# A change to a kernel

A Trainium2 kernel in raw Bass. Each change is traced through the code before it is run; then its result is given, and at the end why.

## The kernel

This version passes the check below. Parts that the changes do not touch are left out, as marked.

~~~python
from contextlib import ExitStack
import numpy as np
import concourse.bass as bass
from concourse import mybir
from concourse.alu_op_type import AluOpType as ALU
ACT = mybir.ActivationFunctionType
F32 = mybir.dt.float32
BF16 = mybir.dt.bfloat16
I32 = mybir.dt.int32
U16 = mybir.dt.uint16
X_AXIS = mybir.AxisListType.X
P = 128
N, D = 1354, 64
T = -(-N // P)
NP = T * P
LAST = N - (T - 1) * P
H = 8
DH = H * D
EPS = 1e-5
CHUNKS = [(c, min(512, N - c)) for c in range(0, N, 512)]
PADDED = [(c, min(512, NP - c)) for c in range(0, NP, 512)]
HALF = N // 2
GROUPS = [(0, 4), (4, 8), (8, T)]
W0 = 3 * D + 1
W2 = D + 1
W3 = D + 3
STAGES = 5
TA = 7
def rows_of(t):
    return LAST if t == T - 1 else P
def graph_kernel(nc, x, adj, fc_w, fc_b, attn_w, attn_b, Qw, Qb, Kw, Kb, Vw, Vb, a, Pw, Pb, W, a3, out):
    with ExitStack() as ctx:
        def sb(name, shape, dt=F32):
            return ctx.enter_context(nc.sbuf_tensor(name, shape, dt))
        def sem(name):
            return ctx.enter_context(nc.semaphore(name))
        AT = sb("AT", [P, T, NP], BF16)
        Z = sb("Z", [P, T, N])
        Zflat = Z[:, :, :].rearrange("p t n -> p (t n)")
# ... lines 40 to 46 stand in the diff
        CEN = sb("CEN", [P, T, D])
        SQ = sb("SQ", [P, T, D])
        STAT = sb("STAT", [P, 8, T])
        XT = sb("XT", [W2, NP])
        NUMT = sb("NUMT", [W2, NP])
        TERMS = sb("TERMS", [P, N], BF16)
# ... lines 53 to 57 left out
        VST = [sb(f"VST{i}", [P, T, W2]) for i in range(2)]
        B0 = sb("B0", [P, T, H])
        NEGC = sb("NEGC", [P, H])
        AB = Z[0:4 * H, T - 1, :]
        R1 = Z[0:4 * H, T - 2, :]
        MID = Z[0:4 * H, T - 3, :].bitcast(BF16)[:, 0:N]
        WH = sb("WH", [P, T, W3])
        IDF = sb("IDF", [P, P])
        IDB = sb("IDB", [P, P], BF16)
        ONES = sb("ONES", [P, P])
        QS, KS = ROW0[0][0:W2, 0:DH], ROW0[0][0:W2, DH:2 * DH]
        VS = ROW0[1][0:W2, 0:DH]
        QKT = ROW0[1][:, DH:DH + 8 * W2].rearrange("p (c d) -> p c d", d=W2)
        VWT = VST[0][0:D, 0:H, :]
# ... lines 72 to 78 stand in the diff
        WA3 = sb("WA3", [D, 2])
        FREP = sb("FREP", [D, P])
        FC1 = sb("FC1", [W2, D])
# ... lines 82 to 86 left out
        PBB = sb("PBB", [P, D])
        SC = sb("SC", [P, 3, T])
        WROW = sb("WROW", [P, T])
        MX = sb("MX", [4 * H, 4])
        MXR = sb("MXR", [4 * H, P])
        G2 = sb("G2", [P, 3, 2 * H])
# ... lines 93 to 100 stand in the diff
        PS = ctx.enter_context(nc.psum_tensor("PS", [P, 8, 512], F32))
        PSflat = PS[:, :, :].rearrange("p b n -> p (b n)")
        PSN = PSflat[:, 0:3072].rearrange("p (t n) -> p t n", n=256)
        PSTR = PSflat[:, 3072:4096].bitcast(BF16)
        ACC = PSflat[:, 0:N]
        ZP = PSflat[:, 1536:1536 + N]
        MISC = PSflat[:, 3072:4096]
        def two_banks(bank, width):
            return (PS[:, bank, 0:TA * width].rearrange("p (t n) -> p t n", n=width),
# ... lines 110 to 116 stand in the diff
        consts, x_pad, idents, an_pads = sem("consts"), sem("x_pad"), sem("idents"), sem("an_pads")
        terms_set, sel_step, lhs_set, b1_in = sem("terms_set"), sem("sel_step"), sem("lhs_set"), sem("b1_in")
        hi_ready, mid_ready, lo_ready, r1_ready = sem("hi_ready"), sem("mid_ready"), sem("lo_ready"), sem("r1_ready")
        x0t_mm, x0t_sb, wts_mm, wts_sb = sem("x0t_mm"), sem("x0t_sb"), sem("wts_mm"), sem("wts_sb")
        fold_mm, fold_sb, hid_mm = sem("fold_mm"), sem("fold_sb"), sem("hid_mm")
        score_dif, score_exp = sem("score_dif"), sem("score_exp")
        xs_ready, an_ready, at_mm, at_lo, at_hi = sem("xs_ready"), sem("an_ready"), sem("at_mm"), sem("at_lo"), sem("at_hi")
        sum0_mm, sum1_mm = sem("sum0_mm"), sem("sum1_mm")
# ... lines 125 to 136 stand in the diff
        waits_done = sem("waits_done")
        p3_ready, acc3_mm, acc3_sb, num3_mm = sem("p3_ready"), sem("acc3_mm"), sem("acc3_sb"), sem("num3_mm")
        elu_in, elu_exp, out_done = sem("elu_in"), sem("elu_exp"), sem("out_done")
        block = ctx.enter_context(nc.Block())
        @block.sync
        def _(sp):
            sp.wait_ge(x_pad, 1)
            sp.dma_start(X[0][:, 0:T - 1, :], x[0:(T - 1) * P, :].rearrange("(t p) d -> p t d", p=P)).then_inc(x_in, 16)
            sp.dma_start(X[0][0:LAST, T - 1, :], x[(T - 1) * P:N, :]).then_inc(x_in, 16)
            for t in range(T):
                if t >= STAGES:
                    sp.wait_ge(an_ready, t - STAGES + 1)
                sp.dma_start(STAGE[0:rows_of(t), t % STAGES, :], adj[t * P:t * P + rows_of(t), :]).then_inc(adj_in[t], 16)
            sp.wait_ge(lhs_set, H)
            for n, (c, w) in enumerate(CHUNKS):
# ... lines 152 to 161 stand in the diff
            def alone(ins, signal):
                count[signal.name] = count.get(signal.name, 0) + 1
                ins.then_inc(signal, 1)
                pool.wait_ge(signal, count[signal.name])
            alone(nc.gpsimd.memset(X[0][:, T - 1, :], 0.0), x_pad)
# ... lines 167 to 174 left out
            for dst, weight, bias in ((QS, Qw, Qb), (KS, Kw, Kb), (VS, Vw, Vb)):
                pool.dma_start(dst[0:D, :], weight).then_inc(w_in, 16)
                pool.dma_start(dst[D:W2, :], bias.unsqueeze(0)).then_inc(w_in, 16)
# ... lines 178 to 181 left out
                pool.dma_start(AW[:, :, k, :], a[k].rearrange("(c p) h -> p c h", p=P)).then_inc(w_in, 16)
            pool.dma_start(PBB[:, :], Pb.partition_broadcast(P)).then_inc(pb_in, 16)
# ... lines 184 to 205 stand in the diff
            act.dma_start(FC1[D:W2, :], fc_b.unsqueeze(0)).then_inc(wb_in, 16)
            act.dma_start(FC2[:, :], fc_w[D:2 * D, :]).then_inc(wb_in, 16)
# ... lines 208 to 210 left out
            nc.scalar.activation(XT[0:D, :], PSflat[0:D, 0:NP], ACT.Copy).then_inc(x0t_sb, 1)
# ... lines 212 to 226 left out
            nc.scalar.activation(AT[:, 8:T, (T - 1) * P:NP], PSTR[:, 8 * P:T * P].rearrange("p (j i) -> p j i", i=P), ACT.Copy).then_inc(at_hi, 1)
# ... lines 228 to 231 left out
            for half in range(2):
                ins = nc.scalar.activation(VWT[:, 4 * half:4 * half + 4, :], PS[0:D, half, 0:4 * W2].rearrange("p (h d) -> p h d", d=W2), ACT.Copy)
            ins.then_inc(wts_sb, 1)
            act.wait_ge(fold_mm, 1)
            nc.scalar.activation(W32[:, :], PS[0:W2, 3, 0:4 * H], ACT.Copy)
# ... lines 237 to 261 stand in the diff
                if reused:
                    act.wait_ge(p_used, (h - 1) * T + t + 1)
                act.sem_inc(waits_done, 1)
                nc.scalar.activation(Z[:, t, :], ROW0[par][:, :], ACT.Identity, bias=B0[:, t, bass.ds(h, 1)]).then_inc(z0_ready, 1)
            def exp(h, t):
                act.wait_ge(leaky_ready, h * T + t + 1)
                act.sem_inc(waits_done, 1)
                nc.scalar.activation(Z[:, t, :], Z[:, t, :], ACT.Exp, bias=NEGC[:, bass.ds(h, 1)]).then_inc(p_ready, 1)
# ... lines 270 to 273 left out
            def head(h, par, first, last):
                for t in range(T):
# ... lines 276 to 283 left out
                    elif not first:
                        exp(h - 1, T - 2 + t)
                    if t == 1 and not first:
                        val_copy(h, par)
# ... lines 288 to 298 stand in the diff
                head(2 * pair + 2, 0, False, False)
            head(H - 1, 1, False, True)
# ... lines 301 to 321 stand in the diff
            chain = sem("dve_chain")
            def link(ins):
                done[0] += 1
                ins.then_inc(chain, 1)
                dve.wait_ge(chain, done[0])
            def wide(ap, n):
                return ap.unsqueeze(2).to_broadcast([P, n, D])
            def thirds(src, dst, lo, hi):
                link(nc.vector.tensor_copy(dst[:, lo:hi, 0:D], src[:, lo:hi, :]))
# ... lines 331 to 351 stand in the diff
            dve.wait_ge(x0t_sb, 1)
            nc.vector.tensor_scalar(X1R[:, :], ONES[0:D, :], XT[0:D, 1:2], None, ALU.mult).then_inc(x1_rows, 1)
            dve.wait_ge(hid_mm, 1)
            link(nc.vector.tensor_copy(NEIGH[:, :], PS[:, 5, 0:D]))
            link(nc.vector.tensor_tensor(CEN[:, :, :], PSflat[:, 3 * 512:3 * 512 + T * D].rearrange("p (t d) -> p t d", d=D), NEIGH[:, :].unsqueeze(1).to_broadcast([P, T, D]), ALU.add))
            link(nc.vector.scalar_tensor_tensor(SQ[:, :, :], CEN[:, :, :], 0.01, CEN[:, :, :], ALU.mult, ALU.max))
            dve.wait_ge(atw_in, 32)
            link(nc.vector.tensor_tensor(CEN[:, :, :], SQ[:, :, :], ATW[:, :].unsqueeze(1).to_broadcast([P, T, D]), ALU.mult))
            link(nc.vector.tensor_reduce(SC[:, 1, :], CEN[:, :, :], X_AXIS, ALU.add))
# ... lines 361 to 367 stand in the diff
                link(nc.vector.tensor_tensor(RDEN[:, lo:hi], PSN[:, lo:hi, W0 - 1], WROW[:, lo:hi], ALU.mult))
# ... lines 369 to 418 stand in the diff
                dve.sem_inc(tiles_picked, 1)
                nc.vector.copy_predicated(Z[:, t, :], AT[:, t, 0:N].bitcast(U16), ZP).then_inc(z_ready, 1)
            def leaky(h, t):
                dve.wait_ge(z_ready, h * T + t + 1)
                nc.vector.scalar_tensor_tensor(Z[:, t, :], Z[:, t, :], 0.2, Z[:, t, :], ALU.mult, ALU.max).then_inc(leaky_ready, 1)
            def normalise_head(h, first):
                dve.wait_ge(num_mm, h + 1)
# ... lines 426 to 435 stand in the diff
                    if t > 0:
                        leaky(h, t - 1)
                    elif nth > 0:
                        leaky(h - 1, T - 1)
                    if t == 5 and nth > 0:
                        normalise_head(h - 1, nth == 1)
            head(0, 0)
            head(1, 1)
# ... lines 444 to 485 stand in the diff
            pe.wait_ge(idents, 3)
            pe.wait_ge(x_in, 32)
            for t in range(T):
                ins = tr(PSflat[0:D, t * P:(t + 1) * P], X[0][:, t, :], IDF[:, :])
            ins.then_inc(x0t_mm, 1)
            pe.wait_ge(x0t_sb, 1)
            pe.wait_ge(wb_in, 3 * 16)
            pe.wait_ge(consts, 1)
# ... lines 494 to 502 left out
            def sums(it, width, signal):
                xs = XS[0] if width == W0 else XS[1]
                for j in range(T):
                    ins = mm(PSN[:, bass.ds(it, 1), 0:width].rearrange("p a n -> p (a n)"),
                             AT[:, j, bass.ds(it * P, P)], xs[:, j, 0:width], start=j == 0, stop=j == T - 1)
                ins.then_inc(signal, 1)
# ... lines 509 to 535 left out
            for h in range(H):
                ins = mm(PS[0:W2, 6, h * D:(h + 1) * D], VWT[:, h, :], PWS[:, h, :], start=True, stop=True)
            ins.then_inc(fold_mm, 1)
            pe.wait_ge(fold_sb, 1)
            pe.wait_ge(x_ready, len(GROUPS))
# ... lines 541 to 579 stand in the diff
                             TERMS[:, c:c + w], start=True, stop=True)
                ins.then_inc(z1_mm, 1)
            def weigh(h, t, par, first):
                k = rows_of(t)
                if t == 0:
                    pe.wait_ge(val_sb, h + 1)
                pe.wait_ge(p_ready, h * T + t + 1)
                for n, (c, w) in enumerate(CHUNKS):
                    if t == 0 and not first:
                        pe.wait_ge(acc_sb, 3 * (h - 1) + n + 1)
                    ins = mm(ACC[0:W2, c:c + w], VST[par][0:k, t, :], Z[0:k, t, c:c + w], start=t == 0, stop=t == T - 1)
                    if t == T - 1:
                        ins.then_inc(acc_mm, 1)
                    if n == len(CHUNKS) - 1 and t < T - 1:
                        ins.then_inc(p_used, 1)
                if t == T - 1:
                    pe.sem_inc(p_used, 1)
            def sums_back(h):
                pe.wait_ge(acc_sb, 3 * h + 3)
                for t in range(T):
                    ins = tr(v_block(t), NUMT[:, t * P:(t + 1) * P], IDF[0:W2, 0:W2])
                ins.then_inc(num_mm, 1)
            def head(h, par, first, last):
                for t in range(T):
                    pe.wait_ge(z_ready, h * T + t + 1)
                    if t < T - 1:
# ... lines 606 to 664 stand in the diff
                for c, w in CHUNKS:
# ... lines 666 to 675 stand in the diff
    import concourse.bacc as _bacc
    from concourse.bass_utils import run_bass_kernel_spmd as _run
    nc = _bacc.Bacc("TRN2", target_bir_lowering=False, num_devices=1)
    arrays, args = {}, []
    for name in _INS:
        arr = np.ascontiguousarray(inputs[name])
        arrays[f"in_{name}_dram"] = arr
        args.append(nc.dram_tensor(f"in_{name}_dram", arr.shape, mybir.dt.from_np(arr.dtype), kind="ExternalInput").ap())
    args.append(nc.dram_tensor("out_dram", (N, D), F32, kind="ExternalOutput").ap())
# ... lines 685 to 687 left out
~~~

## The check

Each version is built for the chip and then run in the instruction-level simulator with its race detector on. The run must end, and the outputs must be finite and agree with the reference within bounds. A version can fail by a data race, a semaphore race, a deadlock, NaN or inf, wrong values, a read of memory that it has not written, or a refusal by the build. The simulator fills memory that was never written with NaN and refuses most reads of bytes that still belong to an earlier tile.

## Change 1, to the kernel above

~~~diff
--- before.py
+++ after.py
@@ -40,7 +40,8 @@
         AN_WORDS = T * NP // 2
         AN = Zflat[:, 0:AN_WORDS].bitcast(BF16).rearrange("p (t n) -> p t n", t=T)
         STAGE = Zflat[:, AN_WORDS:AN_WORDS + STAGES * N].bitcast(I32).rearrange("p (s n) -> p s n", s=STAGES)
-        X = [sb(f"X{i}", [P, T, D]) for i in range(4)]
+        X = [sb(f"X{i}", [P, T, D]) for i in range(3)]
+        X.append(X[0])
         XS = [sb(f"XS{i}", [P, T, W0], BF16) for i in range(2)]
         RES = sb("RES", [P, T, D])
         Y = sb("Y", [P, T, D])
@@ -72,7 +73,8 @@
         PWS = VST[1][0:D, 0:H, 0:D]
         AW = sb("AW", [P, 8, 2, H])
         W32 = sb("W32", [W2, 4 * H])
-        VP = sb("VP", [W2, H, W2])
+        VP = sb("VP", [W2, DH])
+        VALL = sb("VALL", [P, T, DH])
         W3S = sb("W3S", [W2, W3])
         A3 = sb("A3", [D, 2])
         WT = sb("WT", [D, D])
@@ -93,8 +95,9 @@
         RDEN = sb("RDEN", [P, T])
         NRM = sb("NRM", [P, T, D])
         MX3 = sb("MX3", [P, 3])
-        MX3T = sb("MX3T", [3, P + 1])
-        C3 = sb("C3", [P, 5])
+        MX3T = sb("MX3T", [2, P + 1])
+        NEG3 = sb("NEG3", [P, 2])
+        C3 = sb("C3", [P, 2])
         R3 = ROW0[0]
         S3 = sb("S3", [P, T])
         V3 = sb("V3", [P, T])
@@ -110,7 +113,9 @@
                     PS[:, bank + 1, 0:(T - TA) * width].rearrange("p (t n) -> p t n", n=width),
                     lambda t: PS[:, bank + t // TA, t % TA * width:t % TA * width + width])
         VA, VB, v_block = two_banks(6, W2)
-        WHA, WHB, wh_block = two_banks(3, W3)
+        def group_bank(bank, n, width):
+            tiles = GROUPS[n][1] - GROUPS[n][0]
+            return PS[:, bank + n, 0:tiles * width].rearrange("p (t n) -> p t n", n=width)
         x_in, w_in, wb_in = sem("x_in"), sem("w_in"), sem("wb_in")
         adj_in = [sem(f"adj_in{t}") for t in range(T)]
         w3_zero = sem("w3_zero")
@@ -125,12 +130,13 @@
         var_ready, rstd_ready, x_ready = sem("var_ready"), sem("rstd_ready"), sem("x_ready")
         xt_mm, xt_sb = sem("xt_mm"), sem("xt_sb")
         ab_mm, ab_sb = sem("ab_mm"), sem("ab_sb")
-        b0_mm, mxr_ready, max_mm, guards = sem("b0_mm"), sem("mxr_ready"), sem("max_mm"), sem("guards")
-        row_mm, row_sb, val_mm, val_sb = sem("row_mm"), sem("row_sb"), sem("val_mm"), sem("val_sb")
+        b0_mm, b0_sb, mxr_ready, max_mm, guards = sem("b0_mm"), sem("b0_sb"), sem("mxr_ready"), sem("max_mm"), sem("guards")
+        row_mm, row_sb, val_mm, vall_sb, val_sb = sem("row_mm"), sem("row_sb"), sem("val_mm"), sem("vall_sb"), sem("val_sb")
+        val_ones, num_read, last_mm = sem("val_ones"), sem("num_read"), sem("last_mm")
         tiles_picked = sem("tiles_picked")
         z0_ready, z1_mm, z_ready = sem("z0_ready"), sem("z1_mm"), sem("z_ready")
         leaky_ready, p_ready, p_used = sem("leaky_ready"), sem("p_ready"), sem("p_used")
-        acc_mm, acc_sb, num_mm, num_added, norm_step = sem("acc_mm"), sem("acc_sb"), sem("num_mm"), sem("num_added"), sem("norm_step")
+        acc_mm, acc_sb, num_mm, num_added, y_ready = sem("acc_mm"), sem("acc_sb"), sem("num_mm"), sem("num_added"), sem("y_ready")
         wh_mm, wh_sb, guard3 = sem("wh_mm"), sem("wh_sb"), sem("guard3")
         f_rows, f_mm, max3_ready, max3_mm = sem("f_rows"), sem("f_mm"), sem("max3_ready"), sem("max3_mm")
         v3_exp, r3_exp, pb_in, atw_in, x1_rows = sem("v3_exp"), sem("r3_exp"), sem("pb_in"), sem("atw_in"), sem("x1_rows")
@@ -152,10 +158,12 @@
                 for s, ready in enumerate((hi_ready, mid_ready, lo_ready)):
                     sp.wait_ge(ready, n + 1)
                     sp.dma_start(LHS1[96 + s:97 + s, :, c:c + w], TERMS[32 * s + 3 * H:32 * s + 4 * H, c:c + w]).then_inc(b1_in, 16)
-            sp.wait_ge(x_ready, 3 * len(GROUPS) + 1)
-            sp.dma_start(out[0:(T - 1) * P, :].rearrange("(t p) d -> p t d", p=P), Y[:, 0:T - 1, :]).then_inc(out_done, 16)
+            for n, (lo, hi) in enumerate(GROUPS):
+                whole = min(hi, T - 1)
+                sp.wait_ge(x_ready, 3 * len(GROUPS) + n + 1)
+                sp.dma_start(out[lo * P:whole * P, :].rearrange("(t p) d -> p t d", p=P), Y[:, lo:whole, :]).then_inc(out_done, 16)
             sp.dma_start(out[(T - 1) * P:N, :], Y[0:LAST, T - 1, :]).then_inc(out_done, 16)
-            sp.wait_ge(out_done, 32)
+            sp.wait_ge(out_done, (len(GROUPS) + 1) * 16)
         @block.gpsimd
         def _(pool):
             count = {}
@@ -184,22 +192,24 @@
             alone(nc.gpsimd.memset(W3S[:, :], 0.0), w3_zero)
             pool.dma_start(W3S[0:D, 0:D], W).then_inc(w_in, 16)
             alone(nc.gpsimd.memset(W3S[D:W2, D:D + 1], 1.0), consts)
-            alone(nc.gpsimd.memset(VP[:, :, D:W2], 0.0), consts)
-            alone(nc.gpsimd.memset(VP[D:W2, :, D:W2], 1.0), consts)
             alone(nc.gpsimd.memset(TERMS[96:P, :], 1.0), terms_set)
             for k in range(2):
                 alone(nc.gpsimd.tensor_tensor(SELF[:, k, :], IDF[:, k * H:(k + 1) * H], IDF[:, 32 + k * H:32 + (k + 1) * H], ALU.add), sel_step)
                 alone(nc.gpsimd.tensor_tensor(SEL[:, k, :], SELF[:, k, :], IDF[:, 64 + k * H:64 + (k + 1) * H], ALU.add), sel_step)
             alone(nc.gpsimd.tensor_copy(PICK0[:, :, :], SEL[:, 0, :].unsqueeze(2).to_broadcast([P, H, P])), terms_set)
-            for n in range(3 * len(GROUPS) + 1):
+            for n in range(4 * len(GROUPS)):
+                if n == len(GROUPS):
+                    pool.wait_ge(fold_mm, 1)
+                    for values in VST:
+                        alone(nc.gpsimd.memset(values[:, :, D:W2], 1.0), val_ones)
                 if n == 2 * len(GROUPS):
-                    for h in range(H):
-                        pool.wait_ge(norm_step, 2 * h + 2)
+                    pool.wait_ge(y_ready, 1)
+                    for h in range(H - 1):
+                        pool.wait_ge(num_read, 2 * h + 2)
                         alone(nc.gpsimd.tensor_tensor(Y[:, :, :], Y[:, :, :], NRM[:, :, :], ALU.add), num_added)
-                g = GROUPS[n % len(GROUPS)] if n < 3 * len(GROUPS) else (0, T)
+                lo, hi = GROUPS[n % len(GROUPS)]
                 pool.wait_ge(var_ready, n + 1)
-                alone(nc.gpsimd.tensor_tensor(STAT[:, 3, g[0]:g[1]], STAT[:, 2, g[0]:g[1]], STAT[:, 7, g[0]:g[1]],
-                                              ALU.pow), rstd_ready)
+                alone(nc.gpsimd.tensor_tensor(STAT[:, 3, lo:hi], STAT[:, 2, lo:hi], STAT[:, 7, lo:hi], ALU.pow), rstd_ready)
         @block.scalar
         def _(act):
             act.dma_start(FC1[0:D, :], fc_w[0:D, :]).then_inc(wb_in, 16)
@@ -237,25 +247,29 @@
             nc.scalar.activation(W3S[0:D, D + 1:D + 2], PS[0:D, 3, 65:66], ACT.Copy)
             nc.scalar.activation(W3S[0:D, D + 2:D + 3], PS[0:D, 3, 64:65], ACT.Copy)
             nc.scalar.activation(WA3[:, :], PS[0:D, 3, 64:66], ACT.Copy)
-            nc.scalar.activation(VP[:, :, 0:D], PS[0:W2, 6, :].rearrange("p (h d) -> p h d", d=D), ACT.Copy).then_inc(fold_sb, 1)
+            nc.scalar.activation(VP[:, :], PS[0:W2, 6, :], ACT.Copy).then_inc(fold_sb, 1)
             def xt_copy(layer, n):
                 lo, hi = GROUPS[n]
                 act.wait_ge(xt_mm, layer * len(GROUPS) + n + 1)
                 nc.scalar.activation(XT[0:D, lo * P:hi * P], PS[0:D, 6 + n % 2, 0:(hi - lo) * P], ACT.Copy).then_inc(xt_sb, 1)
-            for n, (c, w) in enumerate(CHUNKS):
-                xt_copy(0, n)
+            def vall_copy(lo, hi):
+                for t in range(lo, hi):
+                    act.wait_ge(val_mm, t + 1)
+                    nc.scalar.activation(VALL[:, t, :], PS[:, 1 + t % 2, :], ACT.Copy).then_inc(vall_sb, 1)
+            def ab_copy(n):
+                c, w = CHUNKS[n]
                 act.wait_ge(ab_mm, n + 1)
-                nc.scalar.activation(AB[:, c:c + w], PSflat[0:4 * H, c:c + w], ACT.Copy).then_inc(ab_sb, 1)
-            for n, (c, w) in enumerate(CHUNKS):
+                nc.scalar.activation(AB[:, c:c + w], PS[0:4 * H, 0, 0:w], ACT.Copy)
+                nc.scalar.activation(TERMS[0:32, c:c + w], PS[0:4 * H, 0, 0:w], ACT.Copy).then_inc(hi_ready, 1)
+            def mid_copy(n):
+                c, w = CHUNKS[n]
                 act.wait_ge(r1_ready, n + 1)
                 nc.scalar.activation(TERMS[32:64, c:c + w], R1[:, c:c + w], ACT.Copy).then_inc(mid_ready, 1)
             def row_copy(h, half, par):
                 act.wait_ge(row_mm, 2 * h + half + 1)
                 nc.scalar.activation(ROW0[par][:, half * HALF:(half + 1) * HALF], MISC[:, 0:HALF], ACT.Copy).then_inc(row_sb, 1)
             def val_copy(h, par):
-                act.wait_ge(val_mm, h + 1)
-                nc.scalar.activation(VST[par][:, 0:TA, :], VA, ACT.Copy)
-                nc.scalar.activation(VST[par][:, TA:T, :], VB, ACT.Copy).then_inc(val_sb, 1)
+                nc.scalar.activation(VST[par][:, :, 0:D], VALL[:, :, bass.ds(h * D, D)], ACT.Copy).then_inc(val_sb, 1)
             def z0(h, t, par, reused):
                 if t == 0:
                     act.wait_ge(row_sb, 2 * h + 2)
@@ -288,11 +302,27 @@
                     if not last:
                         if t in (7, 8):
                             row_copy(h + 1, t - 7, 1 - par)
-            val_copy(0, 0)
+            xt_copy(0, 0)
+            ab_copy(0)
+            xt_copy(0, 1)
+            ab_copy(1)
+            mid_copy(0)
+            xt_copy(0, 2)
+            ab_copy(2)
+            vall_copy(0, 2)
+            mid_copy(1)
+            vall_copy(2, 5)
+            mid_copy(2)
+            vall_copy(5, 6)
             row_copy(0, 0, 0)
             row_copy(0, 1, 0)
+            act.wait_ge(b0_sb, 1)
+            z0(0, 0, 0, False)
+            vall_copy(6, T)
+            act.wait_ge(vall_sb, T)
+            act.wait_ge(val_ones, len(VST))
+            val_copy(0, 0)
             act.wait_ge(guards, 1)
-            z0(0, 0, 0, False)
             head(0, 0, True, False)
             with act.Fori(0, H // 2 - 1) as pair:
                 head(2 * pair + 1, 1, False, False)
@@ -301,21 +331,21 @@
             exp(H - 1, T - 2)
             exp(H - 1, T - 1)
             sums_copy(H - 1)
-            for n in range(len(GROUPS)):
+            for n, (lo, hi) in enumerate(GROUPS):
                 xt_copy(1, n)
-            act.wait_ge(wh_mm, 1)
-            nc.scalar.activation(WH[:, 0:TA, :], WHA, ACT.Copy)
-            nc.scalar.activation(WH[:, TA:T, :], WHB, ACT.Copy).then_inc(wh_sb, 1)
+                act.wait_ge(wh_mm, n + 1)
+                nc.scalar.activation(WH[:, lo:hi, :], group_bank(3, n, W3), ACT.Copy).then_inc(wh_sb, 1)
             act.wait_ge(guard3, 1)
-            nc.scalar.activation(V3[:, :], WH[:, :, D + 1], ACT.Exp, bias=C3[:, 4:5]).then_inc(v3_exp, 1)
-            nc.scalar.activation(S3[:, :], WH[:, :, D + 1], ACT.Exp, bias=C3[:, 3:4], scale=-0.8)
+            nc.scalar.activation(V3[:, :], WH[:, :, D + 1], ACT.Exp, bias=C3[:, 0:1]).then_inc(v3_exp, 1)
+            nc.scalar.activation(S3[:, :], WH[:, :, D + 1], ACT.Exp, bias=C3[:, 1:2], scale=-0.8)
             act.wait_ge(f_mm, 1)
-            nc.scalar.activation(R3[:, :], ACC, ACT.Exp, bias=C3[:, 3:4], scale=0.8).then_inc(r3_exp, 1)
+            nc.scalar.activation(R3[:, :], ACC, ACT.Exp, bias=C3[:, 1:2], scale=0.8).then_inc(r3_exp, 1)
             for n, (c, w) in enumerate(CHUNKS):
                 act.wait_ge(acc3_mm, n + 1)
                 nc.scalar.activation(NUMT[:, c:c + w], ZP[0:W2, c:c + w], ACT.Copy).then_inc(acc3_sb, 1)
-            act.wait_ge(elu_in, 1)
-            nc.scalar.activation(SQ[:, :, :], CEN[:, :, :], ACT.Exp).then_inc(elu_exp, 1)
+            for n, (lo, hi) in enumerate(GROUPS):
+                act.wait_ge(elu_in, n + 1)
+                nc.scalar.activation(SQ[:, lo:hi, :], CEN[:, lo:hi, :], ACT.Exp).then_inc(elu_exp, 1)
         @block.vector
         def _(dve):
             done = [0]
@@ -331,21 +361,33 @@
                 link(nc.vector.tensor_tensor(RES[:, lo:hi, :], src[:, lo:hi, :], dst[:, lo:hi, 0:D], ALU.subtract))
                 link(nc.vector.tensor_copy(dst[:, lo:hi, D:2 * D], RES[:, lo:hi, :]))
                 return nc.vector.tensor_tensor(dst[:, lo:hi, 2 * D:3 * D], RES[:, lo:hi, :], dst[:, lo:hi, D:2 * D], ALU.subtract)
+            def tick(ins):
+                done[0] += 1
+                ins.then_inc(chain, 1)
+                return done[0]
             norms = [0]
-            def layer_norm(src, dst, lo, hi):
-                n = hi - lo
-                link(nc.vector.tensor_reduce(STAT[:, 0, lo:hi], src[:, lo:hi, :], X_AXIS, ALU.add))
-                link(nc.vector.tensor_scalar(STAT[:, 1, lo:hi], STAT[:, 0, lo:hi], 1.0 / D, None, ALU.mult))
-                link(nc.vector.tensor_tensor(CEN[:, lo:hi, :], src[:, lo:hi, :], wide(STAT[:, 1, lo:hi], n), ALU.subtract))
-                link(nc.vector.tensor_tensor(SQ[:, lo:hi, :], CEN[:, lo:hi, :], CEN[:, lo:hi, :], ALU.mult))
-                link(nc.vector.tensor_reduce(STAT[:, 4, lo:hi], SQ[:, lo:hi, :], X_AXIS, ALU.add))
-                nc.vector.tensor_scalar(STAT[:, 2, lo:hi], STAT[:, 4, lo:hi], 1.0 / D, EPS, ALU.mult, ALU.add).then_inc(var_ready, 1)
+            def var_of(src, groups, last):
+                def step(op):
+                    for g in groups:
+                        dve.wait_ge(chain, last[g])
+                        last[g] = tick(op(*g))
+                step(lambda lo, hi: nc.vector.tensor_reduce(STAT[:, 0, lo:hi], src[:, lo:hi, :], X_AXIS, ALU.add))
+                step(lambda lo, hi: nc.vector.scalar_tensor_tensor(CEN[:, lo:hi, :], wide(STAT[:, 0, lo:hi], hi - lo), -1.0 / D,
+                                                                   src[:, lo:hi, :], ALU.mult, ALU.add))
+                step(lambda lo, hi: nc.vector.tensor_tensor(SQ[:, lo:hi, :], CEN[:, lo:hi, :], CEN[:, lo:hi, :], ALU.mult))
+                step(lambda lo, hi: nc.vector.tensor_reduce(STAT[:, 4, lo:hi], SQ[:, lo:hi, :], X_AXIS, ALU.add))
+                for lo, hi in groups:
+                    dve.wait_ge(chain, last[lo, hi])
+                    nc.vector.tensor_scalar(STAT[:, 2, lo:hi], STAT[:, 4, lo:hi], 1.0 / D, EPS, ALU.mult, ALU.add).then_inc(var_ready, 1)
+            def scaled(dst, lo, hi):
                 norms[0] += 1
                 dve.wait_ge(rstd_ready, norms[0])
-                return nc.vector.tensor_tensor(dst[:, lo:hi, :], CEN[:, lo:hi, :], wide(STAT[:, 3, lo:hi], n), ALU.mult)
+                return nc.vector.tensor_tensor(dst[:, lo:hi, :], CEN[:, lo:hi, :], wide(STAT[:, 3, lo:hi], hi - lo), ALU.mult)
             def sum_thirds(dst, lo, hi):
                 link(nc.vector.tensor_reduce(dst[:, lo:hi, :], PSN[:, lo:hi, 0:3 * D].rearrange("p t (s d) -> p t d s", s=3), X_AXIS, ALU.add))
             link(nc.vector.memset(STAT[:, 7, :], -0.5))
+            nc.vector.memset(NEG3[:, 0:1], -1.0)
+            nc.vector.memset(NEG3[:, 1:2], -0.8)
             link(nc.vector.memset(NUMT[:, :], 1.0))
             dve.wait_ge(x_in, 32)
             thirds(X[0], XS[0], 0, T).then_inc(xs_ready, 1)
@@ -361,7 +403,7 @@
             link(nc.vector.tensor_scalar(SC[:, 0, :], SC[:, 1, :], ATB[:, 0:1], None, ALU.add))
             link(nc.vector.tensor_tensor(SC[:, 1, :], SC[:, 0, :], SC[:, 0, :], ALU.max))
             nc.vector.tensor_tensor(SC[:, 2, :], SC[:, 0, :], SC[:, 1, :], ALU.subtract).then_inc(score_dif, 1)
-            def layer0(lo, hi):
+            def sums0(lo, hi):
                 n = hi - lo
                 dve.wait_ge(sum0_mm, hi)
                 sum_thirds(NRM, lo, hi)
@@ -369,50 +411,61 @@
                 link(nc.vector.reciprocal(STAT[:, 5, lo:hi], RDEN[:, lo:hi]))
                 link(nc.vector.tensor_tensor(STAT[:, 6, lo:hi], STAT[:, 5, lo:hi], WROW[:, lo:hi], ALU.mult))
                 link(nc.vector.tensor_tensor(NRM[:, lo:hi, :], NRM[:, lo:hi, :], wide(STAT[:, 6, lo:hi], n), ALU.mult))
-                link(nc.vector.tensor_tensor(Y[:, lo:hi, :], NRM[:, lo:hi, :], X[0][:, lo:hi, :], ALU.add))
-                link(layer_norm(Y, X[1], lo, hi))
+                return tick(nc.vector.tensor_tensor(Y[:, lo:hi, :], NRM[:, lo:hi, :], X[0][:, lo:hi, :], ALU.add))
+            def input1(lo, hi):
+                link(scaled(X[1], lo, hi))
                 thirds(X[1], XS[1], lo, hi).then_inc(x_ready, 1)
             for t in range(T):
-                if t == 4:
-                    dve.wait_ge(score_exp, 1)
                 dve.wait_ge(at_mm, t + 1)
                 nc.vector.tensor_copy(AT[:, 0:8, t * P:(t + 1) * P], PSTR[:, 0:8 * P].rearrange("p (j i) -> p j i", i=P)).then_inc(at_lo, 1)
-                for lo, hi in GROUPS[:-1]:
-                    if t == hi:
-                        layer0(lo, hi)
-            layer0(*GROUPS[-1])
+                for g in GROUPS[:-1]:
+                    if t == g[1]:
+                        dve.wait_ge(score_exp, 1)
+                        written = sums0(*g)
+                    if t == g[1] + 1:
+                        var_of(Y, [g], {g: written})
+                    if t == g[1] + 2:
+                        input1(*g)
+            last = GROUPS[-1]
+            written = sums0(*last)
+            var_of(Y, [last], {last: written})
+            input1(*last)
+            def sums1(lo, hi):
+                dve.wait_ge(sum1_mm, hi)
+                sum_thirds(NRM, lo, hi)
+                return tick(nc.vector.scalar_tensor_tensor(Y[:, lo:hi, :], X[1][:, lo:hi, :], 2.0, NRM[:, lo:hi, :], ALU.mult, ALU.add))
             def ab_thirds(n):
                 c, w = CHUNKS[n]
-                dve.wait_ge(ab_sb, n + 1)
-                nc.vector.tensor_copy(TERMS[0:32, c:c + w], AB[:, c:c + w]).then_inc(hi_ready, 1)
                 dve.wait_ge(hi_ready, n + 1)
                 nc.vector.tensor_tensor(R1[:, c:c + w], AB[:, c:c + w], TERMS[0:32, c:c + w], ALU.subtract).then_inc(r1_ready, 1)
+                nc.vector.tensor_reduce(MX[:, n:n + 1], AB[:, c:c + w], X_AXIS, ALU.max)
                 dve.wait_ge(r1_ready, n + 1)
                 link(nc.vector.tensor_copy(MID[:, c:c + w], R1[:, c:c + w]))
                 nc.vector.tensor_tensor(TERMS[64:96, c:c + w], R1[:, c:c + w], MID[:, c:c + w], ALU.subtract).then_inc(lo_ready, 1)
-                link(nc.vector.tensor_reduce(MX[:, n:n + 1], AB[:, c:c + w], X_AXIS, ALU.max))
-            for lo, hi in GROUPS:
-                dve.wait_ge(sum1_mm, hi)
-                sum_thirds(NRM, lo, hi)
-                link(nc.vector.scalar_tensor_tensor(Y[:, lo:hi, :], X[1][:, lo:hi, :], 2.0, NRM[:, lo:hi, :], ALU.mult, ALU.add))
-                layer_norm(Y, X[2], lo, hi).then_inc(x_ready, 1)
-            for n in range(len(CHUNKS)):
+            for n, g in enumerate(GROUPS):
+                written = sums1(*g)
+                var_of(Y, [g], {g: written})
+                if n == 2:
+                    ab_thirds(0)
+                scaled(X[2], *g).then_inc(x_ready, 1)
+            for n in range(1, len(CHUNKS)):
                 ab_thirds(n)
             dve.wait_ge(at_hi, T)
+            dve.wait_ge(lo_ready, len(CHUNKS))
             link(nc.vector.tensor_reduce(MX[:, 3:4], MX[:, 0:3], X_AXIS, ALU.max))
             nc.vector.tensor_scalar(MXR[:, :], ONES[0:4 * H, :], MX[:, 3:4], None, ALU.mult).then_inc(mxr_ready, 1)
             dve.wait_ge(b0_mm, 1)
-            link(nc.vector.tensor_copy(B0[:, :, :], PS[:, 3, 64:64 + T * H].rearrange("p (t h) -> p t h", h=H)))
+            dve.wait_ge(pb_in, 16)
+            nc.vector.tensor_copy(B0[:, :, :], PS[:, 3, 0:T * H].rearrange("p (t h) -> p t h", h=H)).then_inc(b0_sb, 1)
+            nc.vector.tensor_tensor(Y[:, :, :], X[2][:, :, :], PBB[:, :].unsqueeze(1).to_broadcast([P, T, D]), ALU.add).then_inc(y_ready, 1)
             dve.wait_ge(max_mm, 1)
-            link(nc.vector.tensor_copy(G2[:, 0, :], PS[:, 4, 0:2 * H]))
-            link(nc.vector.tensor_tensor(G2[:, 1, :], PS[:, 4, 2 * H:4 * H], G2[:, 0, :], ALU.add))
+            link(nc.vector.tensor_copy(G2[:, 0, :], PS[:, 0, 0:2 * H]))
+            link(nc.vector.tensor_tensor(G2[:, 1, :], PS[:, 0, 2 * H:4 * H], G2[:, 0, :], ALU.add))
             link(nc.vector.scalar_tensor_tensor(G2[:, 2, :], G2[:, 1, :], 0.2, G2[:, 1, :], ALU.mult, ALU.max))
             link(nc.vector.tensor_tensor(G2[:, 0, 0:H], G2[:, 2, 0:H], G2[:, 2, H:2 * H], ALU.max))
             nc.vector.tensor_scalar(NEGC[:, :], G2[:, 0, 0:H], -1.0, None, ALU.mult).then_inc(guards, 1)
             dve.wait_ge(fold_sb, 1)
             nc.vector.tensor_scalar(FREP[:, :], ONES[0:D, :], WA3[:, 0:1], None, ALU.mult).then_inc(f_rows, 1)
-            dve.wait_ge(pb_in, 16)
-            link(nc.vector.tensor_tensor(Y[:, :, :], X[2][:, :, :], PBB[:, :].unsqueeze(1).to_broadcast([P, T, D]), ALU.add))
             def pick(h, t):
                 dve.wait_ge(z0_ready, h * T + t + 1)
                 dve.wait_ge(z1_mm, h * T + t + 1)
@@ -426,10 +479,10 @@
                 if not first:
                     dve.wait_ge(num_added, h)
                 nc.vector.reciprocal(RDEN[:, 0:TA], VA[:, :, D])
-                nc.vector.reciprocal(RDEN[:, TA:T], VB[:, :, D]).then_inc(norm_step, 1)
-                dve.wait_ge(norm_step, 2 * h + 1)
+                nc.vector.reciprocal(RDEN[:, TA:T], VB[:, :, D]).then_inc(num_read, 1)
+                dve.wait_ge(num_read, 2 * h + 1)
                 nc.vector.tensor_tensor(NRM[:, 0:TA, :], VA[:, :, 0:D], wide(RDEN[:, 0:TA], TA), ALU.mult)
-                nc.vector.tensor_tensor(NRM[:, TA:T, :], VB[:, :, 0:D], wide(RDEN[:, TA:T], T - TA), ALU.mult).then_inc(norm_step, 1)
+                nc.vector.tensor_tensor(NRM[:, TA:T, :], VB[:, :, 0:D], wide(RDEN[:, TA:T], T - TA), ALU.mult).then_inc(num_read, 1)
             def head(h, nth):
                 for t in range(T):
                     pick(h, t)
@@ -444,42 +497,48 @@
             with dve.Fori(2, H) as h:
                 head(h, 2)
             leaky(H - 1, T - 1)
-            normalise_head(H - 1, False)
-            dve.wait_ge(num_added, H)
+            def grouped(op, last, after=None):
+                for n, (lo, hi) in enumerate(GROUPS):
+                    if after is not None:
+                        dve.wait_ge(after, n + 1)
+                    if (lo, hi) in last:
+                        dve.wait_ge(chain, last[lo, hi])
+                    last[lo, hi] = tick(op(n, lo, hi))
+            last = {}
+            grouped(lambda n, lo, hi: nc.vector.reciprocal(RDEN[:, lo:hi], group_bank(3, n, W2)[:, :, D]), last, last_mm)
+            dve.wait_ge(num_added, H - 1)
+            grouped(lambda n, lo, hi: nc.vector.tensor_tensor(NRM[:, lo:hi, :], group_bank(3, n, W2)[:, :, 0:D], wide(RDEN[:, lo:hi], hi - lo), ALU.mult), last)
+            grouped(lambda n, lo, hi: nc.vector.tensor_tensor(Y[:, lo:hi, :], Y[:, lo:hi, :], NRM[:, lo:hi, :], ALU.add), last)
+            var_of(Y, GROUPS, last)
             for lo, hi in GROUPS:
-                layer_norm(Y, X[3], lo, hi).then_inc(x_ready, 1)
-            dve.wait_ge(wh_sb, 1)
-            for col, n_op in ((0, D + 2), (1, D + 1)):
-                nc.vector.tensor_reduce(MX3[:, col:col + 1], WH[:, 0:T - 1, n_op], X_AXIS, ALU.max)
+                scaled(X[3], lo, hi).then_inc(x_ready, 1)
+            dve.wait_ge(wh_sb, len(GROUPS))
+            nc.vector.tensor_reduce(MX3[:, 0:2], WH[:, 0:T - 1, D + 1:D + 3].rearrange("p t n -> p n t"), X_AXIS, ALU.max)
             link(nc.vector.tensor_reduce(MX3[:, 2:3], WH[:, 0:T - 1, D + 1], X_AXIS, ALU.min))
-            nc.vector.tensor_tensor(MX3[0:LAST, 0:1], MX3[0:LAST, 0:1], WH[0:LAST, T - 1, D + 2:D + 3], ALU.max)
-            nc.vector.tensor_tensor(MX3[0:LAST, 1:2], MX3[0:LAST, 1:2], WH[0:LAST, T - 1, D + 1:D + 2], ALU.max)
+            nc.vector.tensor_tensor(MX3[0:LAST, 0:2], MX3[0:LAST, 0:2], WH[0:LAST, T - 1, D + 1:D + 3], ALU.max)
             link(nc.vector.tensor_tensor(MX3[0:LAST, 2:3], MX3[0:LAST, 2:3], WH[0:LAST, T - 1, D + 1:D + 2], ALU.min))
-            nc.vector.tensor_scalar(MX3[:, 2:3], MX3[:, 2:3], -1.0, None, ALU.mult).then_inc(max3_ready, 1)
+            nc.vector.scalar_tensor_tensor(MX3[:, 1:2], MX3[:, 2:3], -1.0, MX3[:, 1:2], ALU.mult, ALU.max).then_inc(max3_ready, 1)
             dve.wait_ge(max3_mm, 1)
-            link(nc.vector.tensor_reduce(MX3T[:, P:P + 1], PS[0:3, 6, 0:P], X_AXIS, ALU.max))
-            nc.vector.tensor_scalar(MX3T[:, 0:P], ONES[0:3, :], MX3T[:, P:P + 1], None, ALU.mult).then_inc(max3_ready, 1)
+            link(nc.vector.tensor_reduce(MX3T[:, P:P + 1], PS[0:2, 6, 0:P], X_AXIS, ALU.max))
+            nc.vector.tensor_scalar(MX3T[:, 0:P], ONES[0:2, :], MX3T[:, P:P + 1], None, ALU.mult).then_inc(max3_ready, 1)
             dve.wait_ge(max3_mm, 2)
-            link(nc.vector.tensor_copy(C3[:, 0:3], PS[:, 6, 0:3]))
-            link(nc.vector.tensor_tensor(C3[:, 3:4], C3[:, 0:1], C3[:, 2:3], ALU.max))
-            nc.vector.tensor_scalar(C3[:, 4:5], C3[:, 1:2], -1.0, None, ALU.mult)
-            nc.vector.tensor_scalar(C3[:, 3:4], C3[:, 3:4], -0.8, None, ALU.mult).then_inc(guard3, 1)
+            nc.vector.tensor_tensor(C3[:, :], PS[:, 6, 0:2], NEG3[:, :], ALU.mult).then_inc(guard3, 1)
             dve.wait_ge(v3_exp, 1)
             link(nc.vector.tensor_tensor(WH[:, :, 0:W2], WH[:, :, 0:W2], V3[:, :].unsqueeze(2).to_broadcast([P, T, W2]), ALU.mult))
             dve.wait_ge(r3_exp, 1)
             for t in range(T):
                 nc.vector.scalar_tensor_tensor(Z[:, t, :], R3[:, :], S3[:, t:t + 1], AT[:, t, 0:N], ALU.max, ALU.mult).then_inc(p3_ready, 1)
-            dve.wait_ge(num3_mm, 1)
-            nc.vector.reciprocal(RDEN[:, 0:TA], VA[:, :, D])
-            link(nc.vector.reciprocal(RDEN[:, TA:T], VB[:, :, D]))
-            nc.vector.tensor_tensor(NRM[:, 0:TA, :], VA[:, :, 0:D], wide(RDEN[:, 0:TA], TA), ALU.mult)
-            link(nc.vector.tensor_tensor(NRM[:, TA:T, :], VB[:, :, 0:D], wide(RDEN[:, TA:T], T - TA), ALU.mult))
-            nc.vector.tensor_scalar(CEN[:, :, :], NRM[:, :, :], 0.0, None, ALU.min).then_inc(elu_in, 1)
-            link(nc.vector.tensor_scalar(RES[:, :, :], NRM[:, :, :], 0.0, None, ALU.max))
-            dve.wait_ge(elu_exp, 1)
-            link(nc.vector.scalar_tensor_tensor(NRM[:, :, :], SQ[:, :, :], -1.0, RES[:, :, :], ALU.add, ALU.add))
-            link(nc.vector.tensor_tensor(NRM[:, :, :], NRM[:, :, :], X[3][:, :, :], ALU.add))
-            layer_norm(NRM, Y, 0, T).then_inc(x_ready, 1)
+            last = {}
+            grouped(lambda n, lo, hi: nc.vector.reciprocal(RDEN[:, lo:hi], group_bank(0, n, W2)[:, :, D]), last, num3_mm)
+            grouped(lambda n, lo, hi: nc.vector.tensor_tensor(NRM[:, lo:hi, :], group_bank(0, n, W2)[:, :, 0:D], wide(RDEN[:, lo:hi], hi - lo), ALU.mult), last)
+            for lo, hi in GROUPS:
+                dve.wait_ge(chain, last[lo, hi])
+                nc.vector.tensor_scalar(CEN[:, lo:hi, :], NRM[:, lo:hi, :], 0.0, None, ALU.min).then_inc(elu_in, 1)
+            grouped(lambda n, lo, hi: nc.vector.scalar_tensor_tensor(RES[:, lo:hi, :], NRM[:, lo:hi, :], 0.0, X[3][:, lo:hi, :], ALU.max, ALU.add), last)
+            grouped(lambda n, lo, hi: nc.vector.scalar_tensor_tensor(NRM[:, lo:hi, :], SQ[:, lo:hi, :], -1.0, RES[:, lo:hi, :], ALU.add, ALU.add), last, elu_exp)
+            var_of(NRM, GROUPS, last)
+            for lo, hi in GROUPS:
+                scaled(Y, lo, hi).then_inc(x_ready, 1)
         @block.tensor
         def _(pe):
             mm, tr = nc.tensor.matmul, nc.tensor.transpose
@@ -541,39 +600,49 @@
             with pe.Fori(0, 2) as group:
                 for u in range(4):
                     sums(4 * group + u, 3 * D, sum1_mm)
-            for t in range(8, T):
-                sums(t, 3 * D, sum1_mm)
-            def x_transposed(layer, src, after):
-                for n, (lo, hi) in enumerate(GROUPS):
-                    pe.wait_ge(x_ready, len(GROUPS) * (layer + 1) + n + 1)
-                    if n == 2:
-                        pe.wait_ge(xt_sb, len(GROUPS) * layer + 1)
-                    for t in range(lo, hi):
-                        ins = tr(PS[0:D, 6 + n % 2, (t - lo) * P:(t - lo + 1) * P], src[:, t, :], IDF[:, :])
-                    ins.then_inc(xt_mm, 1)
-                    pe.wait_ge(xt_sb, len(GROUPS) * layer + n + 1)
-                    after(n, *CHUNKS[n])
+            def x_transposed(layer, src, n):
+                lo, hi = GROUPS[n]
+                pe.wait_ge(x_ready, len(GROUPS) * (layer + 1) + n + 1)
+                if n == 2:
+                    pe.wait_ge(xt_sb, len(GROUPS) * layer + 1)
+                for t in range(lo, hi):
+                    ins = tr(PS[0:D, 6 + n % 2, (t - lo) * P:(t - lo + 1) * P], src[:, t, :], IDF[:, :])
+                ins.then_inc(xt_mm, 1)
+            def ab(n):
+                c, w = CHUNKS[n]
+                pe.wait_ge(xt_sb, n + 1)
+                if n > 0:
+                    pe.wait_ge(hi_ready, n)
+                mm(PS[0:4 * H, 0, 0:w], W32[:, :], XT[:, c:c + w], start=True, stop=True).then_inc(ab_mm, 1)
+            def b0(lo, hi):
+                for t in range(lo, hi):
+                    ins = mm(PS[:, 3, t * H:(t + 1) * H], XT[:, t * P:(t + 1) * P], W32[:, 2 * H:3 * H], start=True, stop=True)
+                return ins
+            def values(lo, hi):
+                for t in range(lo, hi):
+                    if t >= 2:
+                        pe.wait_ge(vall_sb, t - 1)
+                    mm(PS[:, 1 + t % 2, :], XT[:, t * P:(t + 1) * P], VP[:, :], start=True, stop=True).then_inc(val_mm, 1)
             def row(h, half):
                 for c in range(0, HALF, 512):
                     w = min(512, HALF - c)
                     ins = mm(MISC[:, c:c + w], PICK0[:, bass.ds(h, 1), :].rearrange("p a n -> p (a n)"),
                              TERMS[:, half * HALF + c:half * HALF + c + w], start=True, stop=True)
                 ins.then_inc(row_mm, 1)
-            def values(h, lo, hi):
-                for t in range(lo, hi):
-                    ins = mm(v_block(t), XT[:, t * P:(t + 1) * P], VP[:, bass.ds(h, 1), :].rearrange("p a n -> p (a n)"), start=True, stop=True)
-                if hi == T:
-                    ins.then_inc(val_mm, 1)
-            pe.wait_ge(consts, 5)
-            pe.wait_ge(terms_set, 2)
-            pe.wait_ge(lhs_set, H)
-            x_transposed(0, X[2], lambda n, c, w: mm(PSflat[0:4 * H, c:c + w], W32[:, :], XT[:, c:c + w], start=True, stop=True).then_inc(ab_mm, 1))
-            for t in range(T):
-                ins = mm(PS[:, 3, 64 + t * H:64 + (t + 1) * H], XT[:, t * P:(t + 1) * P], W32[:, 2 * H:3 * H], start=True, stop=True)
-            ins.then_inc(b0_mm, 1)
-            values(0, 0, T)
+            sums(8, 3 * D, sum1_mm)
+            x_transposed(0, X[2], 0)
+            sums(9, 3 * D, sum1_mm)
+            ab(0)
+            sums(10, 3 * D, sum1_mm)
+            x_transposed(0, X[2], 1)
+            ab(1)
+            b0(0, 8)
+            x_transposed(0, X[2], 2)
+            ab(2)
+            b0(8, T).then_inc(b0_mm, 1)
+            values(0, 6)
             pe.wait_ge(mxr_ready, 1)
-            mm(PS[:, 4, 0:4 * H], MXR[:, :], IDF[0:4 * H, 0:4 * H], start=True, stop=True).then_inc(max_mm, 1)
+            mm(PS[:, 0, 0:4 * H], MXR[:, :], IDF[0:4 * H, 0:4 * H], start=True, stop=True).then_inc(max_mm, 1)
             def z1(h, t):
                 for c, w in CHUNKS:
                     ins = mm(ZP[:, c:c + w], LHS1[:, bass.ds(h, 1), t * P:(t + 1) * P].rearrange("p a n -> p (a n)"),
@@ -606,59 +675,68 @@
                         z1(h, t + 1)
                     elif not last:
                         z1(h + 1, 0)
-                    if t >= 3:
+                    if last and t >= 7:
+                        if t == 7:
+                            weigh(h, 4, par, first)
+                        weigh(h, t - 2, par, first)
+                    elif t >= 3:
                         weigh(h, t - 3, par, first)
                     elif not first:
                         weigh(h - 1, T - 3 + t, 1 - par, False)
                     if t == 4 and not first:
-                        pe.wait_ge(val_sb, h + 1)
                         sums_back(h - 1)
                     if not last:
                         if t == 6:
                             if not first:
-                                pe.wait_ge(norm_step, 2 * h)
+                                pe.wait_ge(num_read, 2 * h)
                             row(h + 1, 0)
                         if t == 7:
                             pe.wait_ge(row_sb, 2 * (h + 1) + 1)
                             row(h + 1, 1)
                         if t == 8:
                             pe.wait_ge(row_sb, 2 * (h + 1) + 2)
-                        if t >= 8:
-                            values(h + 1, 4 * (t - 8), min(4 * (t - 7), T))
             pe.wait_ge(mid_ready, len(CHUNKS))
             pe.wait_ge(lo_ready, len(CHUNKS))
-            pe.wait_ge(val_sb, 1)
             row(0, 0)
             pe.wait_ge(row_sb, 1)
             row(0, 1)
-            pe.wait_ge(guards, 1)
+            pe.wait_ge(row_sb, 2)
+            pe.wait_ge(b0_sb, 1)
             pe.wait_ge(b1_in, 3 * len(CHUNKS) * 16)
             z1(0, 0)
+            values(6, T)
+            pe.wait_ge(guards, 1)
             head(0, 0, True, False)
             with pe.Fori(0, H // 2 - 1) as pair:
                 head(2 * pair + 1, 1, False, False)
                 head(2 * pair + 2, 0, False, False)
             head(H - 1, 1, False, True)
-            for t in range(T - 3, T):
-                weigh(H - 1, t, 1, False)
-            sums_back(H - 1)
-            def group3(n, c, w):
-                for t in range(*GROUPS[n]):
-                    ins = mm(wh_block(t), XT[:, t * P:(t + 1) * P], W3S[:, :], start=True, stop=True)
-                if n == len(GROUPS) - 1:
-                    ins.then_inc(wh_mm, 1)
-                ins = mm(ACC[:, c:c + w], FREP[:, :], XT[0:D, c:c + w], start=True, stop=True)
-                if n == len(GROUPS) - 1:
-                    ins.then_inc(f_mm, 1)
-            pe.wait_ge(acc_sb, 3 * H)
-            pe.wait_ge(norm_step, 2 * H)
+            weigh(H - 1, T - 2, 1, False)
+            weigh(H - 1, T - 1, 1, False)
+            def groups_back(bank, copied, signal):
+                for n, (lo, hi) in enumerate(GROUPS):
+                    pe.wait_ge(acc_sb if signal is last_mm else acc3_sb, copied + n + 1)
+                    for t in range(lo, hi):
+                        ins = tr(PS[:, bank + n, (t - lo) * W2:(t - lo + 1) * W2], NUMT[:, t * P:(t + 1) * P], IDF[0:W2, 0:W2])
+                    ins.then_inc(signal, 1)
+            groups_back(3, 3 * (H - 1), last_mm)
+            pe.wait_ge(num_read, 2 * (H - 1))
+            for n, (lo, hi) in enumerate(GROUPS):
+                x_transposed(1, X[3], n)
+                pe.wait_ge(xt_sb, len(GROUPS) + n + 1)
+                for t in range(lo, hi):
+                    ins = mm(PS[:, 3 + n, (t - lo) * W3:(t - lo + 1) * W3], XT[:, t * P:(t + 1) * P], W3S[:, :], start=True, stop=True)
+                ins.then_inc(wh_mm, 1)
             pe.wait_ge(f_rows, 1)
-            x_transposed(1, X[3], group3)
-            pe.wait_ge(wh_sb, 1)
+            for c, w in CHUNKS[:-1]:
+                mm(ACC[:, c:c + w], FREP[:, :], XT[0:D, c:c + w], start=True, stop=True)
+            pe.wait_ge(wh_sb, len(GROUPS))
             pe.wait_ge(max3_ready, 1)
-            tr(PS[0:3, 6, 0:P], MX3[:, :], IDF[:, :]).then_inc(max3_mm, 1)
+            tr(PS[0:2, 6, 0:P], MX3[:, 0:2], IDF[:, :]).then_inc(max3_mm, 1)
+            c, w = CHUNKS[-1]
+            mm(ACC[:, c:c + w], FREP[:, :], XT[0:D, c:c + w], start=True, stop=True).then_inc(f_mm, 1)
             pe.wait_ge(max3_ready, 2)
-            mm(PS[:, 6, 0:3], MX3T[:, 0:P], IDF[0:3, 0:3], start=True, stop=True).then_inc(max3_mm, 1)
+            mm(PS[:, 6, 0:2], MX3T[:, 0:P], IDF[0:2, 0:2], start=True, stop=True).then_inc(max3_mm, 1)
             for t in range(T):
                 k = rows_of(t)
                 pe.wait_ge(p3_ready, t + 1)
@@ -666,10 +744,8 @@
                     ins = mm(ZP[0:W2, c:c + w], WH[0:k, t, 0:W2], Z[0:k, t, c:c + w], start=t == 0, stop=t == T - 1)
                     if t == T - 1:
                         ins.then_inc(acc3_mm, 1)
-            pe.wait_ge(acc3_sb, len(CHUNKS))
-            for t in range(T):
-                ins = tr(v_block(t), NUMT[:, t * P:(t + 1) * P], IDF[0:W2, 0:W2])
-            ins.then_inc(num3_mm, 1)
+            pe.wait_ge(r3_exp, 1)
+            groups_back(0, 0, num3_mm)
 _INS = ['x', 'adj', 'L0_gnn_fc_w', 'L0_gnn_fc_b', 'L0_gnn_attn_w', 'L0_gnn_attn_b', 'L2_gnn_Qw', 'L2_gnn_Qb',
         'L2_gnn_Kw', 'L2_gnn_Kb', 'L2_gnn_Vw', 'L2_gnn_Vb', 'L2_gnn_a', 'L2_gnn_Pw', 'L2_gnn_Pb', 'L3_gnn_W', 'L3_gnn_a']
 def kernel(**inputs):
~~~

### Trace

1. Diff in order.
- SBUF: `X` has three tensors plus alias `X[3] = X[0]`; `VP` becomes [65,512]; `VALL` [P,11,512] and `NEG3` are new; `MX3T` and `C3` shrink.
- `group_bank` puts group n in bank `bank + n`. New semaphores are `b0_sb`, `vall_sb`, `val_ones`, `num_read`, `last_mm` and `y_ready`.
- SP: output in three groups plus the tail.
- Pool: the `VP` memsets go, `val_ones` memsets arrive, 12 pow trips, and `num_added` reaches 7.
- ACT: `vall_copy`, `ab_copy`, `mid_copy`, a new start order, grouped WH and ELU.
- DVE: `var_of`/`scaled`, interleaved norms, merged maxima, grouped tail.
- PE: `ab`, `b0` and `values` in banks 0, 3 and 1/2; last-head weigh schedule; `groups_back`.

2. Space. Bytes per partition from printed shapes: AT 30976, Z 59576, X 8448, XS 8492, five [11,64] tensors 14080, STAT 352, XT+NUMT 11264, TERMS 2708. That is 135896. ROW0 10832, VST 5720, B0+NEGC 384, WH 2948, IDF/IDB/ONES 1280, AW+W32+VP 2688 and VALL 22528 give 182276. The small printed ones (W3S, WT, FREP, FC1, PBB, MXR, MX3T, SC, G2 and others) add about 3100. LHS1, PICK0 and the rest of lines 53-57 and 82-86 are left out; by use they are near 26000. The estimate is about 211400 against about 208 KiB usable (the Trainium skill, SBUF). It fits narrowly; padding and the unseen shapes leave a risk that cannot be closed exactly.

3. Does `X[3]` destroy live `X[0]` data? The last reader is `sums0`, `Y = NRM + X[0]`, on DVE. The PE transposes of `X[0]` precede `x0t_mm`. `scaled(X[3], ...)` comes after all heads, behind `num_added` 7. Closed.

4. PE drops `wait_ge(consts, 5)`, `terms_set 2` and `lhs_set H`. Is `row(0,0)` still ordered after PICK0 and TERMS[96:]? Pool runs those through `alone`, which waits for each, before its first `rstd_ready`. DVE waits on that before `x_ready`, and PE waits on `x_ready`. W3S row D has the same path. LHS1 is covered because SP waits `lhs_set` H before the b1 DMAs, and PE waits `b1_in`. Closed by the transitive chain.

5. Ones column of VST. Pool at n=3 waits `fold_mm` 1, then sets `values[:, :, D:W2]`. VWT and PWS lie in VST and their reader is the fold matmul, so the write follows it. DVE needs `rstd_ready` 4 only after `sum1_mm`, which PE issues after the fold: no cycle. ACT waits `val_ones` 2 before `val_copy(0, 0)`, and PE waits `val_sb`.

6. Start sequence, PSUM. PSN tile t lies in bank t//2. `x_transposed(0,·,0)` waits `x_ready` 4, so banks 0 and 1 have been read; `ab(0)` writes bank 0. `ab(1)` waits `xt_sb` 2 and `hi_ready` 1, which ACT raises after both bank-0 reads. `b0(0, 8)` writes bank 3 after `x_ready` 5 (tiles 4..7 read) and reads XT tiles 0..7, all copied. `values(0,6)` uses banks 1/2; t=2 waits `vall_sb` 1, t=5 waits 4. The maximum matmul in bank 0 waits `mxr_ready`, behind `hi_ready` 3.

7. Deadlock there? DVE group 2 waits `sum1_mm` 11; PE reaches `sums(10)` after `ab(0)`, which needs only `xt_sb` 1. DVE `ab_thirds(0)` waits `hi_ready` 1, given by ACT `ab_copy(0)`. ACT `ab_copy(1)` needs `x_ready` 5, already given; `mid_copy(0)` needs `r1_ready` 1. Then `x_ready` 6 releases `xt_copy(0, 2)`. ACT next does `ab_copy(2)`, `vall_copy(0,2)`, `mid_copy(1)`, `vall_copy(2,5)`, `mid_copy(2)`, `vall_copy(5,6)`; each partner precedes its wait. PE reaches `values(6, T)` after `z1(0,0)`, and ACT reaches `vall_copy(6, T)` after `z0(0,0)`, which needs `b0_sb` only. t=10 waits `vall_sb` 9. No cycle.

8. `z1(0,0)` writes banks 3..5; bank 3 holds B0, and `b0_sb` is waited for. The first weigh writes banks 0..2: bank 0 was read before `guards`, banks 1 and 2 before `val_sb` 1, since ACT waits `vall_sb` 11. Is `VALL` read too early by its own engine? The same wait closes it.

9. `val_copy(h, par)` lost its `val_mm` wait. Can it overwrite VST[par] under `weigh(h-2, 10)`? For h ≥ 2, ACT's copy of the h-2 sums and its reused `z0` tiles follow PE signals on matmuls later than, or equal to, that one; some calls are in lines left out. The Trainium skill (TensorE) says matmuls complete in program order. With `z0` waiting `p_used` at (h-1)*11+t+1 this closes.

10. Pool and norms. `num_read` is raised to 2h+2 by head h; pool adds for h=0..6. DVE waits `num_added` 7 before the last NRM, then adds itself. Y's initial value is signalled by `y_ready`; its source X[2] is ordered for DVE through `b0_mm`. PE's row at t=6 waits `num_read` 2h, i.e. heads 0..h-1. Counts agree.

11. Last head of PE: t=3..6 weighs 0..3, t=7 weighs 4 and 5, t=8..10 weigh 6..8, then 9 and 10. `weigh(7,5)` at t=7 needs exp(7,5), fed by leaky(7,5) after pick(7,6), whose z1 was issued at t=5. All eleven tiles appear once.

12. `groups_back(3, 21, last_mm)` waits `acc_sb` 22..24; group n is chunk n, with columns 1354..1407 of NUMT from the memset. Banks 3..5 were last read by pick, covered by the final `z_ready`. Width is 260 or 268, under 512. WH matmuls reuse banks 3..5 after `x_ready` 7, which follows every NRM read. The final call uses banks 0..2 after `r3_exp`.

13. Layer-3 maxima. New column 0 is max of D+1, column 1 is max of D+2, column 2 min of D+1. Then column 1 = max(-min, max D+2). NEG3 = [-1, -0.8] gives biases -max and -0.8·guard, equal to the old C3[4] and C3[3]. V3 uses 0:1, S3 and R3 use 1:2. Operands [74,2] and a [P,2,10] reduce match. Bank 6 is rewritten only after `max3_ready` 2.

14. `var_of` waits each group's own tick before each dependent step, and `scaled` counts 12 trips against pool's 12. `MX[:, n]` has no signal itself, but a later `lo_ready` on the in-order DVE follows it (strict FIFO), and a `link` on MID lies between. ELU: `RES = max(NRM,0)+X[3]`, then SQ-1 added behind `elu_exp` n+1; CEN is rewritten only after that. Output: waits 10..12, four DMAs, 64.

15. No fault follows from the printed lines. The riskiest new access is `VST` shared by the pool memset, `val_copy` and fold, closed by `pool.wait_ge(fold_mm, 1)` and `act.wait_ge(val_ones, len(VST))`. What remains is the narrow SBUF total of step 2. The forecast is a pass.

Verdict before the run: it passes the check (chance of passing: 83 in 100).

### Result

The version passed the check.

## Why change 1 passed

A near version deadlocked:

~~~text
DeadlockException: Deadlock detected!
simulate(): machine quiescent with 14 timeline(s) still parked — deadlock:
  Core 0: ACT waits for PE, PE waits for ACT.
  The program has branches, so an instruction said to be still to come may never run.
  Core 0: ACT is stuck at I-327 (Activation, kernel.py:258): val_mm (Sem157) is 6 and must be >= 7. PE I-2459 (Matmult, kernel.py:625) would add 1, but comes 6 instructions after I-2450, where PE is stuck; 4 more instructions would add to it.
[cut]
~~~

From that version to this one:

~~~diff
--- before.py
+++ after.py
@@ -314,10 +314,10 @@
             vall_copy(2, 5)
             mid_copy(2)
-            vall_copy(5, 8)
+            vall_copy(5, 6)
             row_copy(0, 0, 0)
             row_copy(0, 1, 0)
             act.wait_ge(b0_sb, 1)
             z0(0, 0, 0, False)
-            vall_copy(8, T)
+            vall_copy(6, T)
             act.wait_ge(vall_sb, T)
             act.wait_ge(val_ones, len(VST))
~~~

The place most easily broken is the start, where the eleven value tiles are split between ACT and PE. PE issues `values(0, 6)`, then `row(0, 0)`, `pe.wait_ge(row_sb, 1)`, `row(0, 1)`, `pe.wait_ge(row_sb, 2)` and `z1(0, 0)`, and only then `values(6, T)`. ACT raises `row_sb` in `row_copy`. ACT may therefore ask for only six value tiles before its row copies. `vall_copy(5, 6)` waits for `val_mm` 6, which `values(0, 6)` reaches. The row copies then release PE, and `vall_copy(6, T)` comes after them.

The near version had `vall_copy(5, 8)` ahead of `row_copy(0, 0, 0)`. Its tile 6 needs `val_mm` 7. The message gives exactly that: `val_mm` is 6 and must be >= 7, the next adder is still to come on PE, and 4 more would add (tiles 7 to 10). PE's own wait is not shown in full; it is likely `pe.wait_ge(row_sb, 1)`, whose increment stands behind ACT's stuck copy.

The rule comes from the code and the message: each engine runs its program in order, so a wait ahead of an increment that the partner needs must not need work that the partner issues only after its own wait for that increment. Bank reuse also holds: `values` at tile 5 waits `vall_sb` 4.

On a chip. No chip run of this version is shown, and a pass in the simulator leaves that open.

The trace in hindsight. The forecast was right. Step 7 decided it, by pairing the copies with the value matmuls on both sides of the row and `z1` work.

Step 7 is false in "which needs `b0_sb` only": at t = 0 `z0` also runs `act.wait_ge(row_sb, 2 * h + 2)`, here `row_sb` 2. The step never pairs `row_copy` with `row`, the link that the near version broke. Step 12 is false in "Width is 260 or 268": the third group has three tiles, so 195 or 201.

Step 15 named `VST` as the riskiest access, not the six-tile split. Step 2 rested on shapes left out, and the result settles that the allocation fits. Step 9 rested partly on calls left out; the pass shows no race found there in the simulator.

To carry over. When a change splits a producer loop on one engine around waits on another, check that the consumer's copies ahead of its own releasing increment ask for no more tiles than the producer issues before its wait.
